# A change to a kernel

A Trainium2 kernel in raw Bass. Each change is traced through the code before it is run; then its result is given, and at the end why.

## The inputs

From the reference program:

~~~python
kernel_name = 'mk_vit_tower_d1_tok_img1024_r4_39790a'
~~~

The reference program's inputs, by name, type and shape:

~~~text
x: float32 [16, 3, 96, 96]
L0_tok_W: float32 [256, 768]
L0_tok_b: float32 [256]
L0_tok_cls_token: float32 [1, 1, 256]
L0_tok_pos_embed: float32 [1, 37, 256]
L0_attn_w_qkv: float32 [768, 256]
L0_attn_w_proj: float32 [256, 256]
L0_attn_b_proj: float32 [256]
L0_attn_q_gamma: float32 [16]
L0_attn_q_beta: float32 [16]
L0_attn_k_gamma: float32 [16]
L0_attn_k_beta: float32 [16]
L0_ffn_w_gate: int32 [768, 256]
L0_ffn_w_up: int32 [768, 256]
L0_ffn_w_down: int32 [256, 768]
~~~

## The kernel

This version passes the check below. Parts that the changes do not touch are left out, as marked.

~~~python
import math
from contextlib import ExitStack
import numpy as np
import concourse.bass as bass
from concourse import mybir
IMAGES, CHANNELS, SIDE, PATCH = 16, 3, 96, 16
GRID = SIDE // PATCH
TOK = GRID * GRID + 1
T = IMAGES * TOK
P = 128
DIM, HEADS, HD, HIDDEN = 256, 16, 16, 768
HALF = HD // 2
PATCH_DIM = CHANNELS * PATCH * PATCH
KP = PATCH_DIM // P
KD = DIM // P
KH = HIDDEN // P
TILES = [(a, min(P, T - a)) for a in range(0, T, P)]
NT = len(TILES)
PAIRS = IMAGES // 2
COLS = T // 2
EPS, EPS_HEAD = 1e-5, 1e-6
GUESS, GUESS_HEAD = 0.5 ** (1 / 3), (0.5 / HD) ** (1 / 3)
CODE_SCALE = 1.0 / 127.0
CH = P // HD
ROWS_HALF = P // 2
HALF_HEADS = ROWS_HALF // HD
SLOT_HEAD = [c * CH + r * HALF_HEADS + i for r in range(2) for c in range(2) for i in range(HALF_HEADS)]
REP = 3
GROUPS = 6
GROUP_HEAD = [0, 3, 6, 9, 12, 13]
VALUE_HEADS = [[3 * g + r for g in range(5)] + ([15] if r == 2 else []) for r in range(REP)]
HV = HD + 2
WIDE = [64, TOK + 1]
ROWS = 64 + WIDE[1]
K_RING = 3
VROW = TOK + 3
WTOK = TOK + 1
def _order(text):
    return [(w.rstrip("0123456789"), int(w[len(w.rstrip("0123456789")):])) for w in text.split()]
PE_ORDER = _order("""
embed0 embed1 embed2 embed3 norm0 qk0 v0 norm1 embed4 qk1 norm2 v1 norm3 rope0 qk2 v2 score0 qk3 rope1
shift0 norm4 v3 probT0 score1 qk4 shift1 rope2 mix0 score2 probT1 v4 shift2 attnT0 mix1 probT2 score3
attnT1 mix2 shift3 proj0 score4 probT3 rope3 attnT2 shift4 mix3 rope4 probT4 score5 attnT3 mix4 shift5
proj1 score6 probT5 attnT4 shift6 renorm0 mix5 probT6 score7 attnT5 mix6 shift7 proj2 probT7 attnT6
renorm1 mix7 proj3 attnT7 renorm2 proj4 ffn0 ffn1 renorm3 ffn2 ffn3 renorm4 ffn4 ffn5 ffn6 ffn7 ffn8
down0 down1 ffn9 step0 ffn10 step1 ffn11 step2 step3 step4 step5""")
ACT_ORDER = _order("""
embed0 embed1 scale0 embed2 norm0 embed3 keep0 scale1 qk0 scale2 v0 norm1 rms0 keep1 embed4 qk1 scale3
norm2 v1 keep2 norm3 scale4 qk2 v2 rms1 keep3 qk3 rms2 norm4 exp0 keep4 probT0 v3 exp1 qk4 probT1 rms3
exp2 attnT0 probT2 v4 rms4 attnT1 exp3 probT3 attnT2 exp4 probT4 attnT3 proj0 exp5 rescale0 probT5 exp6
renorm0 attnT4 probT6 proj1 attnT5 exp7 rescale1 probT7 attnT6 proj2 renorm1 rescale2 attnT7 renorm2
proj3 rescale3 proj4 gate0 gate1 renorm3 hid0 rescale4 gate2 hid1 gate3 renorm4 hid2 gate4 hid3 gate5
hid4 gate6 hid5 hid6 gate7 hid7 gate8 gate9 hid8 gate10 hid9 hid10 gate11 hid11""")
DVE_ORDER = _order("""
# ... lines 55 to 61 left out
POOL_ORDER = _order("""
beta0 cut0 add1 load0 load1 add2 cut1 load2 cut2 cut3 cut4 add4 cut5 cut6""")
EARLY = 4
WARM = 10
def build(nc, xwT, selT, tok_rows, wqkT, wvT, wpT, b_proj, gammas, betas, tab, tabT, maskT,
          wgT, wuT, wdT, out):
    f32, f32r = mybir.dt.float32, mybir.dt.float32r
    ALU, ACT, AX = mybir.AluOpType, mybir.ActivationFunctionType, mybir.AxisListType
    with ExitStack() as ctx:
        def sb(name, shape, dt=f32):
            return ctx.enter_context(nc.sbuf_tensor(name, shape, dt))
        def sem(name):
            return ctx.enter_context(nc.semaphore(name))
# ... lines 75 to 83 left out
        wqk_in = sb("wqk_in", [P, KD, 2 * DIM])
        wqk_mean = sb("wqk_mean", [P, KD, 2 * HEADS])
        wv_in = sb("wv_in", [P, KD, DIM])
        wp_in = sb("wp_in", [P, KD, DIM])
# ... lines 88 to 99 left out
        mask = sb("mask", [P, HALF_HEADS])
        ident = sb("ident", [P, P])
        h0 = sb("h0", [P, NT, DIM])
        x1 = sb("x1", [P, NT, DIM])
        stats, mv = sb("stats", [P, 2, NT, 6]), sb("mv", [P, 2, NT, 2])
        log_var, guess, newton, rstd, shift = (
            sb(name, [P, 2 * NT]) for name in ("log_var", "guess", "newton", "rstd", "shift"))
        consts = sb("consts", [P, 4])
        lnT = sb("lnT", [P, KD, T])
        lnT_hi, lnT_lo = sb("lnT_hi", [P, KD, T], f32r), sb("lnT_lo", [P, KD, T], f32r)
        square = sb("square", [P, 2, 2 * DIM])
        part_a, part_b = sb("part_a", [P, 2, 2 * DIM]), sb("part_b", [P, 2, 2 * DIM])
        qk = sb("qk", [P, 2, 2 * DIM])
        ssum, hlog, hguess = sb("ssum", [P, NT, 32]), sb("hlog", [P, NT, 32]), sb("hguess", [P, NT, 32])
        hnewton, hrstd = sb("hnewton", [P, NT, 32]), sb("hrstd", [P, NT, 32])
        qT, kT = sb("qT", [P, KD, T + 1]), sb("kT", [P, KD, T])
        k_heads = sb("k_heads", [P, K_RING, KD, HALF_HEADS, 2 * TOK])
        v_tok = sb("v_tok", [P, NT, REP, GROUPS, HV])
        v_rep = sb("v_rep", [P, PAIRS, 2, REP, GROUPS, HV])
        top = sb("top", [P, 2, HEADS], f32r)
        minus_ident = sb("minus_ident", [P, P], f32r)
        x_room = xw_in[:].rearrange("p k n -> p (k n)")
        prob = x_room[:, T:T + 2 * HEADS * VROW].rearrange("p (u n) -> p u n", u=2)
        room = T + 2 * HEADS * VROW
        probT = x_room[:, room:room + 2 * GROUPS * ROWS].rearrange("p (u g n) -> p u g n", u=2, g=GROUPS)
        rsum = sb("rsum", [P, 2, HEADS])
        attn = sb("attn", [P, 2, HEADS, HD])
        attnT = sb("attnT", [P, KD, T])
        room += 2 * GROUPS * ROWS
        ln = x_room[:, room:room + NT * DIM].rearrange("p (t n) -> p t n", t=NT)
        silu = x_room[:, 0:T].rearrange("p (u n) -> p u n", u=2)
        hid = x_room[:, T:2 * T].rearrange("p (u n) -> p u n", u=2)
        res = h0
        ps = ctx.enter_context(nc.psum_tensor("ps", [P, 8, 512], f32))
        patch_in = [sem(f"patch_in{k}") for k in range(KP)]
        warm_made = sem("warm_made")
        rows_loaded, wqk_loaded = sem("rows_loaded"), sem("wqk_loaded")
        wv_loaded, wp_loaded, tab_loaded = sem("wv_loaded"), sem("wp_loaded"), sem("tab_loaded")
        ffn_loaded = [sem(f"ffn_loaded{k}") for k in range(3)]
        ident_made, padded, ones_made = sem("ident_made"), sem("padded"), sem("ones_made")
        pads_made = sem("pads_made")
        minus_made = sem("minus_made")
        sel_hi_made, rows_lo_made = sem("sel_hi_made"), sem("rows_lo_made")
        patch_hi, patch_lo = sem("patch_hi"), sem("patch_lo")
        wqk_meaned, wqk_centred = sem("wqk_meaned"), sem("wqk_centred")
        rope_made, tabs_step, beta_made = sem("rope_made"), sem("tabs_step"), sem("beta_made")
        embedded, h0_kept, stat_step, guess_step, newton_step, rstd_made, shift_made = map(
            sem, ["embedded", "h0_kept", "stat_step", "guess_step", "newton_step", "rstd_made", "shift_made"])
        normed, lnT_in, lnT_kept, lnT_hi_made, lnT_split = map(
            sem, ["normed", "lnT_in", "lnT_kept", "lnT_hi_made", "lnT_split"])
        qk_in, squared, summed, hguess_step, hnewton_step, hrstd_made = map(
            sem, ["qk_in", "squared", "summed", "hguess_step", "hnewton_step", "hrstd_made"])
        consts_made = sem("consts_made")
        heads_cut = [sem(f"heads_cut{p}") for p in range(PAIRS)]
        parts_added = [sem(f"parts_added{t}") for t in range(NT)]
        parts_made, roped = sem("parts_made"), sem("roped")
        qkT_in, q_ready, k_ready = sem("qkT_in"), sem("q_ready"), sem("k_ready")
        v_in, v_kept = sem("v_in"), sem("v_kept")
        v_spread = [sem(f"v_spread{p}") for p in range(PAIRS)]
        scored, topped, shifted, prob_made = map(sem, ["scored", "topped", "shifted", "prob_made"])
        probT_in, probT_kept, mixed, rsum_made, attn_made = map(
            sem, ["probT_in", "probT_kept", "mixed", "rsum_made", "attn_made"])
        attnT_in, attnT_kept = map(sem, ["attnT_in", "attnT_kept"])
        projected, x1_made = sem("projected"), sem("x1_made")
        gate_in, up_in, silu_made, hid_made, hid_hi_made, hid_split = map(
            sem, ["gate_in", "up_in", "silu_made", "hid_made", "hid_hi_made", "hid_split"])
        down_in = [sem(f"down_in{t}") for t in range(NT)]
        res_made, stored = sem("res_made"), sem("stored")
        SCORE_BANK, PT_BANK, MIX_BANK = 0, 2, 4
        LN_BANK, QK_BANK, VT_BANK = 5, 6, 7
        NORM_BANK = [LN_BANK, VT_BANK]
        GATE_BANK, UP_BANK = [2, 3], [0, 1]
        DOWN_BANK = [4, 5, 6, 7, 4]
        def ahead(stage, other):
            return sum(name == stage for name, _ in PE_ORDER[:PE_ORDER.index(other)])
        attnT_bank = ps[:, LN_BANK, 0:KD * P].rearrange("p (c j n) -> p c j n", c=KD, j=2)[:, :, :, 0:TOK]
        def attnT_of(p):
            return attnT[:, :, 2 * p * TOK:2 * (p + 1) * TOK].rearrange("p c (j n) -> p c j n", j=2)
        def tile_for(tokens):
            return -(-tokens // P)
        def spreads(p):
            for b in (2 * p, 2 * p + 1):
                for t in range(b * TOK // P, tile_for(b * TOK + VROW)):
                    lo, hi = max(b * TOK, t * P), min(b * TOK + VROW, t * P + P)
                    for r in range(REP):
                        yield b, t, r, lo, hi
        def add_parts(queue, engine, t):
            n = TILES[t][1]
            queue.wait_ge(parts_made, 3 * (t + 1))
            engine.tensor_tensor(out=part_a[0:n, t % 2, :], in0=part_a[0:n, t % 2, :],
                                 in1=part_b[0:n, t % 2, :], op=ALU.add).then_inc(parts_added[t], 1)
        def cut_heads(queue, engine, p):
            queue.wait_ge(k_ready, tile_for(2 * (p + 1) * TOK))
            if p >= K_RING:
                queue.wait_ge(scored, p - K_RING + 1)
            engine.tensor_tensor(
                out=k_heads[:, p % K_RING],
                in0=kT[:, :, None, 2 * p * TOK:2 * (p + 1) * TOK].broadcast_to([P, KD, HALF_HEADS, 2 * TOK]),
                in1=mask[:, None, :, None].broadcast_to([P, KD, HALF_HEADS, 2 * TOK]),
                op=ALU.mult).then_inc(heads_cut[p], 1)
        block = ctx.enter_context(nc.Block())
        @block.sync
        def _(sp):
# ... lines 203 to 215 left out
            sp.wait_ge(ones_made, 3)
            for p in range(PAIRS):
                sp.wait_ge(v_kept, 2 * tile_for((2 * p + 1) * TOK + VROW))
                for b, t, r, lo, hi in spreads(p):
                    k = r * VROW + lo - b * TOK
                    sp.dma_start(v_rep[k:k + hi - lo, p, b % 2, r, :, :],
                                 v_tok[lo - t * P:hi - t * P, t, r, :, :]).then_inc(v_spread[p], 16)
# ... lines 223 to 227 left out
        def _(pool):
            nc.gpsimd.memset(ident[:], 0.0).then_inc(ident_made, 1)
            pool.wait_ge(ident_made, 1)
            nc.gpsimd.affine_select(out=ident[:], in_=ident[:], compare_op=ALU.not_equal, fill=1.0,
                                    base=0, pattern=[[-1, P]], channel_multiplier=1).then_inc(ident_made, 1)
            pool.wait_ge(ident_made, 2)
            nc.gpsimd.tensor_scalar(minus_ident[:], ident[:], -1.0, None, ALU.mult).then_inc(minus_made, 1)
            for i, c in enumerate((EPS, math.log(GUESS), EPS_HEAD, math.log(GUESS_HEAD))):
                nc.gpsimd.memset(consts[:, i:i + 1], c).then_inc(consts_made, 1)
            nc.gpsimd.memset(one_row[:], 1.0).then_inc(padded, 1)
            nc.gpsimd.memset(qT[:, :, T:T + 1], 0.0).then_inc(padded, 1)
            nc.gpsimd.memset(v_tok[:, :, :, :, 0:HD], 0.0).then_inc(ones_made, 1)
            nc.gpsimd.memset(v_tok[:, :, :, :, HD:HV], 1.0).then_inc(ones_made, 1)
            nc.gpsimd.memset(v_rep[:], 0.0).then_inc(ones_made, 1)
            pool.wait_ge(patch_lo, KP)
            probs = prob.rearrange("p u (h k) -> p (u h) k", k=VROW)
            nc.gpsimd.memset(probs[:, :, TOK:VROW], 0.0).then_inc(pads_made, 1)
            pool.wait_ge(tab_loaded, 80)
            nc.gpsimd.tensor_tensor(out=rope_a[:], in0=tab_sb[:, 0],
# ... lines 247 to 251 left out
            for j in range(2):
                for w in range(2):
                    nc.gpsimd.tensor_scalar(bT[:, j, w, :], tabT_sb[:, j, w, :], bet[:, j, w:w + 1],
                                            None, ALU.mult).then_inc(tabs_step, 1)
            pool.wait_ge(tabs_step, 4)
            nc.gpsimd.tensor_tensor(out=betaT[:], in0=bT[:, 0], in1=bT[:, 1],
                                    op=ALU.add).then_inc(tabs_step, 1)
            def spread_beta():
                pool.wait_ge(tabs_step, 5)
                nc.gpsimd.tensor_copy(beta_all[:], betaT[:, :, None, :].broadcast_to([P, 2, IMAGES, TOK])
                                      ).then_inc(beta_made, 1)
            def load_ffn(i):
                if i == 0:
                    for load in patch_in:
                        pool.wait_ge(load, 16)
                dst, src = [(wg, wgT), (wu, wuT), (wd, wdT)][i]
                pool.dma_start(dst[:], src).then_inc(ffn_loaded[i], 16)
# ... lines 269 to 278 left out
        def _(act):
            nc.scalar.preload_act_table_set("natural_log_exp_and_others")
            act.wait_ge(rows_loaded, 32)
            nc.scalar.copy(rows_hi[:], rows_in[:]).then_inc(sel_hi_made, 1)
            nc.scalar.copy(sel[:], sel_in[:]).then_inc(sel_hi_made, 1)
            for k in range(KP):
                act.wait_ge(patch_in[k], 16)
                nc.scalar.copy(xw_hi[:, k, :], xw_in[:, k, :]).then_inc(patch_hi, 1)
            def guess_rstd(which, t):
                n, i = TILES[t][1], which * NT + t
                act.wait_ge(stat_step, 2 * i + 2)
                nc.scalar.activation(log_var[0:n, i:i + 1], mv[0:n, which, t, 1:2], ACT.Ln,
                                     bias=consts[0:n, 0:1]).then_inc(guess_step, 1)
                act.wait_ge(guess_step, 2 * i + 1)
                nc.scalar.activation(guess[0:n, i:i + 1], log_var[0:n, i:i + 1], ACT.Exp, scale=-0.5,
                                     bias=consts[0:n, 1:2]).then_inc(guess_step, 1)
            def apply_norm(which, t, src):
                n, i = TILES[t][1], which * NT + t
                act.wait_ge(shift_made, i + 1)
                if i == 0:
                    act.wait_ge(patch_lo, KP)
                nc.scalar.activation(ln[0:n, t, :], src, ACT.Identity, bias=shift[0:n, i:i + 1],
                                     scale=rstd[0:n, i:i + 1]).then_inc(normed, 1)
            def keep_h0(t):
                n = TILES[t][1]
                act.wait_ge(stat_step, 2 * t + 1)
                nc.scalar.copy(h0[0:n, t, :], ps[0:n, t, 0:DIM]).then_inc(h0_kept, 1)
            def keep_lnT(t):
                a, n = TILES[t]
                act.wait_ge(lnT_in, t + 1)
                nc.scalar.activation(lnT[:, :, a:a + n],
                                     ps[:, NORM_BANK[0], 0:KD * n].rearrange("p (c n) -> p c n", c=KD),
                                     ACT.Copy, scale=-1.0).then_inc(lnT_kept, 1)
            def lnT_upper(t):
                a, n = TILES[t]
                act.wait_ge(lnT_in, NT + t + 1)
                nc.scalar.activation(lnT_hi[:, :, a:a + n],
                                     ps[:, NORM_BANK[1], 0:KD * n].rearrange("p (c n) -> p c n", c=KD),
                                     ACT.Copy, scale=-1.0).then_inc(lnT_hi_made, 1)
            def squares(t):
                n = TILES[t][1]
                act.wait_ge(qk_in, t + 1)
                if t >= 2:
                    act.wait_ge(summed, t - 1)
                nc.scalar.activation(square[0:n, t % 2, :], ps[0:n, QK_BANK, :], ACT.Square
                                     ).then_inc(squared, 1)
            def values(t):
                n = TILES[t][1]
                act.wait_ge(v_in, t + 1)
                if t == 0:
                    act.wait_ge(ones_made, 3)
                for r0, r1, g, c0, c1 in ((0, 2, 5, 0, 160), (2, 3, 6, 160, 256)):
                    nc.scalar.copy(v_tok[0:n, t, r0:r1, 0:g, 0:HD],
                                   ps[0:n, VT_BANK, c0:c1].rearrange("p (r g d) -> p r g d", g=g, d=HD)
                                   ).then_inc(v_kept, 1)
            def guess_heads(t):
                n = TILES[t][1]
                act.wait_ge(summed, t + 1)
                nc.scalar.activation(hlog[0:n, t, :], ssum[0:n, t, :], ACT.Ln, scale=1.0 / HD,
                                     bias=consts[0:n, 2:3]).then_inc(hguess_step, 1)
                act.wait_ge(hguess_step, 2 * t + 1)
                nc.scalar.activation(hguess[0:n, t, :], hlog[0:n, t, :], ACT.Exp, scale=-0.5,
                                     bias=consts[0:n, 3:4]).then_inc(hguess_step, 1)
            def exponentials(p):
                act.wait_ge(shifted, p + 1)
                if p == 0:
                    act.wait_ge(pads_made, 1)
                if p >= 2:
                    act.wait_ge(probT_in, 2 * (p - 1))
                s = ps[0:ROWS, SCORE_BANK:SCORE_BANK + KD, 0:CH * WTOK].rearrange("p c (h k) -> p c h k", k=WTOK)
                nc.scalar.activation(prob[0:ROWS, p % 2, :].rearrange("p (c h k) -> p c h k", c=KD, k=VROW)[:, :, :, 0:TOK],
                                     s[:, :, :, 0:TOK], ACT.Exp).then_inc(prob_made, 1)
            def keep_attnT(p):
                act.wait_ge(attnT_in, p + 1)
                nc.scalar.copy(attnT_of(p), attnT_bank).then_inc(attnT_kept, 1)
            def keep_probT(p):
                if p >= 2:
                    act.wait_ge(mixed, p - 1)
                for i in range(2):
                    act.wait_ge(probT_in, 2 * p + i + 1)
                    nc.scalar.copy(probT[0:REP * VROW, p % 2, 3 * i:3 * i + 3, :],
                                   ps[0:REP * VROW, PT_BANK + i, 0:3 * ROWS].rearrange("p (g n) -> p g n", g=3)
                                   ).then_inc(probT_kept, 1)
            def hidden_upper(u):
                half, j = divmod(u, KH)
                act.wait_ge(hid_made, u + 1)
                nc.scalar.copy(hid_hi[:, j, half * COLS:(half + 1) * COLS], hid[:, u % 2, :]
                               ).then_inc(hid_hi_made, 1)
            def gates(u):
                act.wait_ge(gate_in, u + 1)
                if u == 0:
                    act.wait_ge(prob_made, PAIRS)
                if u >= 2:
                    act.wait_ge(hid_made, u - 1)
                nc.scalar.activation(silu[:, u % 2, :], ps[:, GATE_BANK[u % 2], 0:COLS], ACT.Silu,
                                     scale=CODE_SCALE).then_inc(silu_made, 1)
            steps = {"embed": lambda t: guess_rstd(0, t), "scale": lambda t: apply_norm(0, t, ps[0:TILES[t][1], t, 0:DIM]), "keep": keep_h0,
                     "norm": keep_lnT, "qk": squares, "v": values, "rms": guess_heads,
                     "exp": exponentials, "probT": keep_probT, "attnT": keep_attnT,
                     "proj": lambda t: guess_rstd(1, t),
                     "rescale": lambda t: apply_norm(1, t, x1[0:TILES[t][1], t, :]),
                     "renorm": lnT_upper, "gate": gates, "hid": hidden_upper}
            act.wait_ge(consts_made, 4)
            for stage, i in ACT_ORDER:
                steps[stage](i)
        @block.vector
        def _(dve):
            nc.vector.memset(warm[:], 1.0).then_inc(warm_made, 1)
            dve.wait_ge(sel_hi_made, 1)
            nc.vector.tensor_tensor(out=rows_lo[:], in0=rows_in[:], in1=rows_hi[:].bitcast(f32),
                                    op=ALU.subtract).then_inc(rows_lo_made, 1)
            for k in range(KP):
                dve.wait_ge(patch_hi, k + 1)
                nc.vector.tensor_tensor(out=xw_lo[:, k, :], in0=xw_in[:, k, :],
                                        in1=xw_hi[:, k, :].bitcast(f32), op=ALU.subtract
                                        ).then_inc(patch_lo, 1)
            wqk_heads = wqk_in[:].rearrange("p c (h d) -> p (c h) d", d=HD)
            means = wqk_mean[:].rearrange("p c h -> p (c h)")
            def centre_wqk(_):
                dve.wait_ge(wqk_loaded, 16)
                nc.vector.tensor_reduce(means, wqk_heads, AX.X, ALU.add).then_inc(wqk_meaned, 1)
                dve.wait_ge(wqk_meaned, 1)
                nc.vector.scalar_tensor_tensor(out=wqk_heads, in0=means[:, :, None].broadcast_to([P, KD * 2 * HEADS, HD]),
                                               scalar=-1.0 / HD, in1=wqk_heads, op0=ALU.mult, op1=ALU.add
                                               ).then_inc(wqk_centred, 1)
            def moments(which, t, src):
                n, i = TILES[t][1], which * NT + t
                nc.vector.bn_stats(stats[0:n, which, t, :], src).then_inc(stat_step, 1)
                dve.wait_ge(stat_step, 2 * i + 1)
                nc.vector.bn_aggr(mv[0:n, which, t, :], stats[0:n, which, t, :]).then_inc(stat_step, 1)
            def norm_scale(which, t):
                n, i = TILES[t][1], which * NT + t
                v, y, z = mv[0:n, which, t, 1:2], guess[0:n, i:i + 1], newton[0:n, i:i + 1]
                dve.wait_ge(guess_step, 2 * i + 2)
                nc.vector.tensor_tensor(out=z, in0=y, in1=y, op=ALU.mult).then_inc(newton_step, 1)
                dve.wait_ge(newton_step, 2 * i + 1)
                nc.vector.scalar_tensor_tensor(out=z, in0=v, scalar=EPS, in1=z, op0=ALU.add, op1=ALU.mult
                                               ).then_inc(newton_step, 1)
            def norm_shift(which, t):
                n, i = TILES[t][1], which * NT + t
                y, z, r = (a[0:n, i:i + 1] for a in (guess, newton, rstd))
                dve.wait_ge(newton_step, 2 * i + 2)
                nc.vector.scalar_tensor_tensor(out=r, in0=z, scalar=-3 * GUESS ** 2, in1=y,
                                               op0=ALU.add, op1=ALU.mult).then_inc(rstd_made, 1)
                dve.wait_ge(rstd_made, i + 1)
                nc.vector.scalar_tensor_tensor(out=shift[0:n, i:i + 1], in0=mv[0:n, which, t, 0:1],
                                               scalar=-1.0, in1=r, op0=ALU.mult,
                                               op1=ALU.mult).then_inc(shift_made, 1)
            def lnT_lower(t):
                a, n = TILES[t]
                dve.wait_ge(lnT_hi_made, t + 1)
                nc.vector.scalar_tensor_tensor(
                    out=lnT_lo[:, :, a:a + n], in0=ps[:, NORM_BANK[1], 0:KD * n].rearrange("p (c n) -> p c n", c=KD),
                    scalar=-1.0, in1=lnT_hi[:, :, a:a + n].bitcast(f32), op0=ALU.mult, op1=ALU.subtract
                    ).then_inc(lnT_split, 1)
            def sum_squares(t):
                n = TILES[t][1]
                dve.wait_ge(squared, t + 1)
                nc.vector.tensor_reduce(ssum[0:n, t, :],
                                        square[0:n, t % 2, :].rearrange("p (h d) -> p h d", d=HD),
                                        AX.X, ALU.add).then_inc(summed, 1)
            def rope_parts(t):
# ... lines 441 to 452 left out
                for s in range(2):
                    o, i = slice(s * HALF, (s + 1) * HALF), slice((1 - s) * HALF, (2 - s) * HALF)
                    nc.vector.tensor_tensor(out=b[:, :, :, o], in0=x[:, :, :, i],
                                            in1=rope_b[0:n, t, :, None, o].broadcast_to([n, 2, HEADS, HALF]),
                                            op=ALU.mult).then_inc(parts_made, 1)
            def head_scale(t):
                n = TILES[t][1]
                v, y, z = (a[0:n, t, :] for a in (ssum, hguess, hnewton))
                dve.wait_ge(hguess_step, 2 * t + 2)
                nc.vector.tensor_tensor(out=z, in0=y, in1=y, op=ALU.mult).then_inc(hnewton_step, 1)
                dve.wait_ge(hnewton_step, 2 * t + 1)
                nc.vector.scalar_tensor_tensor(out=z, in0=v, scalar=HD * EPS_HEAD, in1=z, op0=ALU.add,
                                               op1=ALU.mult).then_inc(hnewton_step, 1)
            def scale_heads(t):
                n = TILES[t][1]
                y, z, r = (a[0:n, t, :] for a in (hguess, hnewton, hrstd))
                dve.wait_ge(hnewton_step, 2 * t + 2)
                nc.vector.scalar_tensor_tensor(out=r, in0=z, scalar=-3 * HD * GUESS_HEAD ** 2, in1=y,
                                               op0=ALU.add, op1=ALU.mult).then_inc(hrstd_made, 1)
                dve.wait_ge(hrstd_made, t + 1)
                dve.wait_ge(parts_added[t], 1)
                if t >= 2:
                    dve.wait_ge(qkT_in, t - 1)
                nc.vector.tensor_tensor(
                    out=qk[0:n, t % 2, :].rearrange("p (h d) -> p h d", d=HD),
                    in0=part_a[0:n, t % 2, :].rearrange("p (h d) -> p h d", d=HD),
                    in1=r[:, :, None].broadcast_to([n, 2 * HEADS, HD]),
                    op=ALU.mult).then_inc(roped, 1)
            def keep_qkT(t):
                a, n = TILES[t]
                dve.wait_ge(qkT_in, t + 1)
                if t == 0:
                    dve.wait_ge(beta_made, 1)
                src = ps[:, VT_BANK, 0:4 * n].rearrange("p (w c n) -> p w c n", w=2, c=KD)
                beta = beta_all[:].rearrange("p w b k -> p w (b k)")
                for w, (dst, ready) in enumerate(((qT, q_ready), (kT, k_ready))):
                    nc.vector.tensor_tensor(out=dst[:, :, a:a + n],
                                            in0=beta[:, w:w + 1, a:a + n].broadcast_to([P, KD, n]),
                                            in1=src[:, w], op=ALU.subtract).then_inc(ready, 1)
            def residual(t):
                n = TILES[t][1]
                dve.wait_ge(projected, t + 1)
                if t == 0:
                    dve.wait_ge(h0_kept, NT)
                nc.vector.tensor_tensor(out=x1[0:n, t, :], in0=ps[0:n, QK_BANK, 0:DIM], in1=h0[0:n, t, :],
                                        op=ALU.add).then_inc(x1_made, 1)
                dve.wait_ge(x1_made, t + 1)
                moments(1, t, x1[0:n, t, :])
            def take_top(p):
                dve.wait_ge(scored, p + 1)
                s = ps[0:ROWS, SCORE_BANK:SCORE_BANK + KD, 0:CH * WTOK].rearrange("p c (h k) -> p c h k", k=WTOK)[:, :, :, 0:TOK]
                tops = top[0:ROWS, p % 2, :].rearrange("p (c h) -> p c h", c=KD)
                nc.vector.tensor_reduce(tops, s, AX.X, ALU.max).then_inc(topped, 1)
            def normalise(p):
                dve.wait_ge(mixed, p + 1)
                o = ps[0:ROWS, MIX_BANK, 0:HEADS * HV].rearrange("p (h d) -> p h d", d=HV)
                nc.vector.reciprocal(rsum[0:ROWS, p % 2, :], o[:, :, HD]).then_inc(rsum_made, 1)
                dve.wait_ge(rsum_made, p + 1)
                if p >= 2:
                    dve.wait_ge(attnT_in, p - 1)
                nc.vector.tensor_tensor(out=attn[0:ROWS, p % 2], in0=o[:, :, 0:HD],
                                        in1=rsum[0:ROWS, p % 2, :, None].broadcast_to([ROWS, HEADS, HD]),
                                        op=ALU.mult).then_inc(attn_made, 1)
            def hidden_lower(u):
                half, j = divmod(u, KH)
                cols = slice(half * COLS, (half + 1) * COLS)
                dve.wait_ge(hid_hi_made, u + 1)
                nc.vector.tensor_tensor(out=hid_lo[:, j, cols], in0=hid[:, u % 2, :],
                                        in1=hid_hi[:, j, cols].bitcast(f32), op=ALU.subtract
                                        ).then_inc(hid_split, 1)
            def result(t):
                n = TILES[t][1]
                dve.wait_ge(down_in[t], 1)
                nc.vector.scalar_tensor_tensor(out=res[0:n, t, :], in0=ps[0:n, DOWN_BANK[t], 0:DIM],
                                               scalar=CODE_SCALE, in1=x1[0:n, t, :],
                                               op0=ALU.mult, op1=ALU.add).then_inc(res_made, 1)
            def hidden(u):
                dve.wait_ge(silu_made, u + 1)
                dve.wait_ge(up_in, u + 1)
                if u == 0:
                    dve.wait_ge(probT_in, 2 * (PAIRS - 1))
                if u >= 2:
                    dve.wait_ge(hid_split, u - 1)
                nc.vector.scalar_tensor_tensor(out=hid[:, u % 2, :], in0=ps[:, UP_BANK[u % 2], 0:COLS],
                                               scalar=CODE_SCALE, in1=silu[:, u % 2, :],
                                               op0=ALU.mult, op1=ALU.mult).then_inc(hid_made, 1)
            def first_moments(t):
                dve.wait_ge(embedded, t + 1)
                moments(0, t, ps[0:TILES[t][1], t, 0:DIM])
            steps = {"embed": first_moments, "centre": centre_wqk,
                     "newton": lambda t: norm_scale(0, t), "scale": lambda t: norm_shift(0, t),
                     "squares": sum_squares, "parts": rope_parts,
                     "add": lambda t: add_parts(dve, nc.vector, t),
                     "cut": lambda p: cut_heads(dve, nc.vector, p), "rootms": head_scale, "rms": scale_heads, "rope": keep_qkT,
                     "top": take_top, "mix": normalise, "proj": residual,
                     "renewton": lambda t: norm_scale(1, t), "rescale": lambda t: norm_shift(1, t), "renorm": lnT_lower,
                     "up": hidden, "hid": hidden_lower, "down": result}
            for stage, i in DVE_ORDER:
                steps[stage](i)
        @block.tensor
        def _(pe):
            def split_product(dst, steps, first=True, last=True):
                for i, (lhs, rhs) in enumerate(steps):
                    m = nc.tensor.matmul(dst, lhs, rhs, start=first and i == 0,
                                         stop=last and i == len(steps) - 1)
                return m
            def embed_upper(t, k):
                a, n = TILES[t]
                pe.wait_ge(patch_hi, k + 1)
                split_product(ps[0:n, t, 0:DIM], [(x_hi[:, k, a:a + n], w_hi[:, k, :])], False, False)
            def embed_lower(t, k):
                a, n = TILES[t]
                pe.wait_ge(patch_lo, k + 1)
                return split_product(ps[0:n, t, 0:DIM], [(x_hi[:, k, a:a + n], w_lo[:, k, :]),
                                                         (x_lo[:, k, a:a + n], w_hi[:, k, :])], False, k == KP - 1)
            def embed_rows(t):
                a, n = TILES[t]
                pe.wait_ge(sel_hi_made, 2)
                pe.wait_ge(rows_lo_made, 1)
                split_product(ps[0:n, t, 0:DIM], [(sel[:, a:a + n], rows_hi[:]), (sel[:, a:a + n], rows_lo[:])],
                              True, False)
            def finish_embedding(t):
                for k in range(EARLY, KP):
                    embed_upper(t, k)
                    m = embed_lower(t, k)
                m.then_inc(embedded, 1)
            pe.wait_ge(warm_made, 1)
            for _ in range(WARM):
                nc.tensor.matmul(ps[:, VT_BANK, :], warm[:, 0:P], warm[:], start=True, stop=True)
            for t in range(NT):
                embed_rows(t)
# ... lines 584 to 604 left out
            def project_qk(t):
                a, n = TILES[t]
                pe.wait_ge(lnT_kept, t + 1)
                if t == 0:
                    pe.wait_ge(wqk_centred, 1)
                else:
                    pe.wait_ge(parts_made, 3 * t)
                split_product(ps[0:n, QK_BANK, :],
                              [(lnT[:, c, a:a + n], wqk_in[:, c, :]) for c in range(KD)]
                              ).then_inc(qk_in, 1)
            def project_v(t):
                a, n = TILES[t]
                pe.wait_ge(lnT_kept, t + 1)
                if t == 0:
                    pe.wait_ge(wv_loaded, 16)
                else:
                    pe.wait_ge(v_kept, 2 * t)
                if ahead("rope", ("v", t)):
                    pe.wait_ge(k_ready, ahead("rope", ("v", t)))
                split_product(ps[0:n, VT_BANK, 0:DIM],
                              [(lnT[:, c, a:a + n], wv_in[:, c, :]) for c in range(KD)]
                              ).then_inc(v_in, 1)
            def transpose_qk(t):
                n = TILES[t][1]
                pe.wait_ge(roped, t + 1)
                pe.wait_ge(v_kept, 2 * ahead("v", ("rope", t)))
                if t >= 1:
                    pe.wait_ge(k_ready, t)
                for w in range(4):
                    m = nc.tensor.transpose(ps[:, VT_BANK, w * n:(w + 1) * n],
                                            qk[0:n, t % 2, w * P:(w + 1) * P], ident[0:n, 0:n])
                m.then_inc(qkT_in, 1)
            def project_out(t):
                a, n = TILES[t]
                pe.wait_ge(attnT_kept, min(PAIRS, -(-(a + n) // (2 * TOK))))
                if t == 0:
                    pe.wait_ge(wp_loaded, 32)
                    pe.wait_ge(parts_made, 3 * NT)
                else:
                    pe.wait_ge(x1_made, t)
                steps = [(one_row[:, 0:n], bp_in[:])] + [(attnT[:, c, a:a + n], wp_in[:, c, :]) for c in range(KD)]
                split_product(ps[0:n, QK_BANK, 0:DIM], steps).then_inc(projected, 1)
            def score(p):
                pe.wait_ge(heads_cut[p], 1)
                pe.wait_ge(q_ready, tile_for(min(T, (2 * p + 1) * TOK + WIDE[1])))
                if p == 0:
                    pe.wait_ge(padded, 2)
# ... lines 652 to 654 left out
                for c in range(KD):
                    for j in range(2):
                        a = (2 * p + j) * TOK
                        for r in range(2):
                            rows = slice(r * ROWS_HALF, (r + 1) * ROWS_HALF)
                            cols = slice(c * HALF_HEADS * WTOK, (c + 1) * HALF_HEADS * WTOK)
                            dst = ps[64 * j:64 * j + WIDE[j], SCORE_BANK + r, cols].rearrange("p (h k) -> p h k", k=WTOK)
                            m = nc.tensor.matmul(dst[:, :, 0:TOK],
                                                 qT[rows, c, a:a + WIDE[j]],
                                                 k_heads[rows, p % K_RING, c, :, j * TOK:(j + 1) * TOK],
                                                 start=c == 0, stop=True, skip_group_check=True)
                m.then_inc(scored, 1)
            def shift_scores(p):
                pe.wait_ge(topped, p + 1)
                if p == 0:
                    pe.wait_ge(minus_made, 1)
                for r in range(2):
                    tops = top[0:ROWS, p % 2, r * CH:(r + 1) * CH]
                    m = nc.tensor.matmul(ps[0:ROWS, SCORE_BANK + r, 0:CH * WTOK], minus_ident[0:ROWS, 0:ROWS],
                                         tops[:, :, None].broadcast_to([ROWS, CH, WTOK]), start=False, stop=True,
                                         skip_group_check=True)
                m.then_inc(shifted, 1)
            def transpose_prob(p):
                pe.wait_ge(prob_made, p + 1)
                if p == 0:
                    pe.wait_ge(h0_kept, PT_BANK + 2)
                for g in range(GROUPS):
                    if p >= 1 and g % 3 == 0:
                        pe.wait_ge(probT_kept, 2 * (p - 1) + g // 3 + 1)
                    a = GROUP_HEAD[g] * VROW
                    m = nc.tensor.transpose(ps[0:REP * VROW, PT_BANK + g // 3, (g % 3) * ROWS:(g % 3 + 1) * ROWS],
                                            prob[0:ROWS, p % 2, a:a + REP * VROW], ident[0:ROWS, 0:ROWS])
                    if g % 3 == 2:
                        m.then_inc(probT_in, 1)
            def mix(p):
                pe.wait_ge(probT_kept, 2 * (p + 1))
                pe.wait_ge(v_spread[p], 16 * len(list(spreads(p))))
                if p == 0:
                    pe.wait_ge(h0_kept, MIX_BANK + 1)
                else:
                    pe.wait_ge(attn_made, p)
                for g in range(GROUPS):
                    for j in range(2):
                        q = slice(64 * j, 64 * j + WIDE[j])
                        if g < GROUPS - 1:
                            cols = slice(g * REP * HV, (g + 1) * REP * HV)
                            v = v_rep[0:REP * VROW, p, j, :, g, :]
                        else:
                            cols = slice(15 * HV, 16 * HV)
                            v = v_rep[0:REP * VROW, p, j, REP - 1, g, :]
                        m = nc.tensor.matmul(ps[q, MIX_BANK, cols], probT[0:REP * VROW, p % 2, g, q], v,
                                             start=True, stop=True)
                m.then_inc(mixed, 1)
            def transpose_attn(p):
                pe.wait_ge(attn_made, p + 1)
                if p == 0:
                    pe.wait_ge(lnT_kept, NT)
                else:
                    pe.wait_ge(attnT_kept, p)
                flat = attn[0:ROWS, p % 2].rearrange("p h d -> p (h d)")
                for c in range(KD):
                    m = nc.tensor.transpose(ps[:, LN_BANK, c * P:c * P + ROWS],
                                            flat[:, c * P:(c + 1) * P], ident[0:ROWS, 0:ROWS])
                m.then_inc(attnT_in, 1)
            def gate_up(u):
                half, j = divmod(u, KH)
                pe.wait_ge(lnT_split, tile_for((half + 1) * COLS))
                cols, units = slice(half * COLS, (half + 1) * COLS), slice(j * P, (j + 1) * P)
                if u == 0:
                    pe.wait_ge(ffn_loaded[0], 16)
                    pe.wait_ge(ffn_loaded[1], 16)
                    pe.wait_ge(probT_kept, 2 * PAIRS)
                    pe.wait_ge(prob_made, PAIRS)
                if u >= 2:
                    pe.wait_ge(silu_made, u - 1)
                split_product(ps[:, GATE_BANK[u % 2], 0:COLS],
                              [(wg[:, c, units], x[:, c, cols]) for c in range(KD) for x in (lnT_hi, lnT_lo)]
                              ).then_inc(gate_in, 1)
                if u >= 2:
                    pe.wait_ge(hid_made, u - 1)
                split_product(ps[:, UP_BANK[u % 2], 0:COLS],
                              [(wu[:, c, units], x[:, c, cols]) for c in range(KD) for x in (lnT_hi, lnT_lo)]
                              ).then_inc(up_in, 1)
            def down_product(t, units, last):
                a, n = TILES[t]
                return split_product(ps[0:n, DOWN_BANK[t], 0:DIM],
                                     [(h[:, j, a:a + n], wd[:, j, :]) for j in units for h in (hid_hi, hid_lo)],
                                     units[0] == 0, last)
            def down(t):
                pe.wait_ge(hid_split, KH)
                if t == 0:
                    pe.wait_ge(ffn_loaded[2], 16)
                    pe.wait_ge(attn_made, PAIRS)
                    pe.wait_ge(attnT_kept, PAIRS)
                down_product(t, range(KH), True).then_inc(down_in[t], 1)
            def down_step(j):
                pe.wait_ge(hid_split, KH + j + 1)
                if j == 0:
                    pe.wait_ge(x1_made, NT)
                    pe.wait_ge(lnT_split, NT)
                    pe.wait_ge(res_made, 1)
                for t in range(2, NT):
                    m = down_product(t, [j], j == KH - 1)
                    if j == KH - 1:
                        m.then_inc(down_in[t], 1)
            steps = {"embed": finish_embedding, "norm": lambda t: transpose_ln(0, t), "qk": project_qk,
                     "v": project_v, "rope": transpose_qk, "score": score, "shift": shift_scores, "probT": transpose_prob,
                     "mix": mix, "attnT": transpose_attn, "proj": project_out,
                     "renorm": lambda t: transpose_ln(1, t), "ffn": gate_up, "down": down,
# ... lines 764 to 766 left out
def _chunks(a):
    k = a.shape[0] // P
    return np.ascontiguousarray(a.reshape(k, P, -1).transpose(1, 0, 2))
def _rotary():
    inv = (1.0 / np.float32(10000.0) ** (np.arange(HALF, dtype=np.float32) / np.float32(HALF))).astype(np.float32)
    freq = np.outer(np.arange(TOK, dtype=np.float32), inv).astype(np.float32)
    cos = np.cos(np.concatenate([freq, freq], -1))
    sin = np.sin(np.concatenate([-freq, freq], -1))
    scale = np.float32(HD ** -0.5)
    return np.stack([np.stack([cos * scale, cos]), np.stack([sin * scale, sin])]).astype(np.float32)
def kernel(x, L0_tok_W, L0_tok_b, L0_tok_cls_token, L0_tok_pos_embed, L0_attn_w_qkv, L0_attn_w_proj,
# ... lines 778 to 784 left out
    cols = np.zeros((PATCH_DIM, IMAGES, TOK), f)
# ... lines 786 to 800 left out
    tabT = np.tile(rot.transpose(3, 0, 1, 2), (P // HD, 1, 1, 1))
# ... lines 802 to 805 left out
    betas = np.tile(np.stack([np.stack(b, -1), np.stack([v[swap] for v in b], -1)], 1), (P // HD, 1, 1))
    arrays = {
# ... lines 808 to 818 left out
        "maskT": np.tile(np.repeat(np.eye(HALF_HEADS, dtype=f), HD, axis=0), (2, 1)),
# ... lines 820 to 825 left out
    for name, a in arrays.items():
        a = np.ascontiguousarray(a)
        given[f"in_{name}"] = a
        args[name] = nc.dram_tensor(f"in_{name}", a.shape, mybir.dt.from_np(a.dtype), kind="ExternalInput").ap()
    out = nc.dram_tensor("out", (T, DIM), mybir.dt.float32, kind="ExternalOutput").ap()
# ... lines 831 to 834 left out
~~~

## The check

Each version is built for the chip and then run in the instruction-level simulator with its race detector on. The run must end, and the outputs must be finite and agree with the reference within bounds. A version can fail by a data race, a semaphore race, a deadlock, NaN or inf, wrong values, a read of memory that it has not written, or a refusal by the build. The simulator fills memory that was never written with NaN and refuses most reads of bytes that still belong to an earlier tile. The race detector takes semaphore waits and drains, with what follows from them, as order. Queue order serves between TensorE's matmuls and transposes, except in the row-tile case below; on another engine it does not order a compute instruction's write after an earlier compute instruction's read, whatever the distance. It also counts as data races, when nothing orders them, two engines on one PSUM bank and 32-partition quadrant, reads included; two matmuls from different row tiles of one tiling mode into one bank and quadrant; and two Pool instructions in which different Q7 cores both read or both write the same 16 partitions, the cores being counted from each operand's start partition. A wait on an engine's compute instruction covers its earlier compute instructions. Most reads of SBUF or PSUM bytes last written under another tensor's name are refused, padding included.

## Change 1, to the kernel above

~~~diff
--- before.py
+++ after.py
@@ -32,6 +32,7 @@
 HV = HD + 2
 WIDE = [64, TOK + 1]
 ROWS = 64 + WIDE[1]
+USED = 64 + TOK
 K_RING = 3
 VROW = TOK + 3
 WTOK = TOK + 1
@@ -121,11 +122,11 @@
         x_room = xw_in[:].rearrange("p k n -> p (k n)")
         prob = x_room[:, T:T + 2 * HEADS * VROW].rearrange("p (u n) -> p u n", u=2)
         room = T + 2 * HEADS * VROW
-        probT = x_room[:, room:room + 2 * GROUPS * ROWS].rearrange("p (u g n) -> p u g n", u=2, g=GROUPS)
+        probT = x_room[:, room:room + 4 * GROUPS * TOK].rearrange("p (u n) -> p u n", u=2)
         rsum = sb("rsum", [P, 2, HEADS])
         attn = sb("attn", [P, 2, HEADS, HD])
         attnT = sb("attnT", [P, KD, T])
-        room += 2 * GROUPS * ROWS
+        room += 4 * GROUPS * TOK
         ln = x_room[:, room:room + NT * DIM].rearrange("p (t n) -> p t n", t=NT)
         silu = x_room[:, 0:T].rearrange("p (u n) -> p u n", u=2)
         hid = x_room[:, T:2 * T].rearrange("p (u n) -> p u n", u=2)
@@ -344,7 +345,7 @@
                 if p == 0:
                     act.wait_ge(pads_made, 1)
                 if p >= 2:
-                    act.wait_ge(probT_in, 2 * (p - 1))
+                    act.wait_ge(probT_in, p - 1)
                 s = ps[0:ROWS, SCORE_BANK:SCORE_BANK + KD, 0:CH * WTOK].rearrange("p c (h k) -> p c h k", k=WTOK)
                 nc.scalar.activation(prob[0:ROWS, p % 2, :].rearrange("p (c h k) -> p c h k", c=KD, k=VROW)[:, :, :, 0:TOK],
                                      s[:, :, :, 0:TOK], ACT.Exp).then_inc(prob_made, 1)
@@ -355,10 +356,10 @@
                 if p >= 2:
                     act.wait_ge(mixed, p - 1)
                 for i in range(2):
-                    act.wait_ge(probT_in, 2 * p + i + 1)
-                    nc.scalar.copy(probT[0:REP * VROW, p % 2, 3 * i:3 * i + 3, :],
-                                   ps[0:REP * VROW, PT_BANK + i, 0:3 * ROWS].rearrange("p (g n) -> p g n", g=3)
-                                   ).then_inc(probT_kept, 1)
+                    if i == 0:
+                        act.wait_ge(probT_in, p + 1)
+                    nc.scalar.copy(probT[0:REP * VROW, p % 2, i * GROUPS * TOK:(i + 1) * GROUPS * TOK],
+                                   ps[0:REP * VROW, PT_BANK + i, 0:GROUPS * TOK]).then_inc(probT_kept, 1)
             def hidden_upper(u):
                 half, j = divmod(u, KH)
                 act.wait_ge(hid_made, u + 1)
@@ -505,13 +506,13 @@
                 nc.vector.tensor_reduce(tops, s, AX.X, ALU.max).then_inc(topped, 1)
             def normalise(p):
                 dve.wait_ge(mixed, p + 1)
-                o = ps[0:ROWS, MIX_BANK, 0:HEADS * HV].rearrange("p (h d) -> p h d", d=HV)
-                nc.vector.reciprocal(rsum[0:ROWS, p % 2, :], o[:, :, HD]).then_inc(rsum_made, 1)
+                o = ps[0:USED, MIX_BANK, 0:HEADS * HV].rearrange("p (h d) -> p h d", d=HV)
+                nc.vector.reciprocal(rsum[0:USED, p % 2, :], o[:, :, HD]).then_inc(rsum_made, 1)
                 dve.wait_ge(rsum_made, p + 1)
                 if p >= 2:
                     dve.wait_ge(attnT_in, p - 1)
-                nc.vector.tensor_tensor(out=attn[0:ROWS, p % 2], in0=o[:, :, 0:HD],
-                                        in1=rsum[0:ROWS, p % 2, :, None].broadcast_to([ROWS, HEADS, HD]),
+                nc.vector.tensor_tensor(out=attn[0:USED, p % 2], in0=o[:, :, 0:HD],
+                                        in1=rsum[0:USED, p % 2, :, None].broadcast_to([USED, HEADS, HD]),
                                         op=ALU.mult).then_inc(attn_made, 1)
             def hidden_lower(u):
                 half, j = divmod(u, KH)
@@ -530,7 +531,7 @@
                 dve.wait_ge(silu_made, u + 1)
                 dve.wait_ge(up_in, u + 1)
                 if u == 0:
-                    dve.wait_ge(probT_in, 2 * (PAIRS - 1))
+                    dve.wait_ge(probT_in, PAIRS)
                 if u >= 2:
                     dve.wait_ge(hid_split, u - 1)
                 nc.vector.scalar_tensor_tensor(out=hid[:, u % 2, :], in0=ps[:, UP_BANK[u % 2], 0:COLS],
@@ -678,14 +679,15 @@
                 pe.wait_ge(prob_made, p + 1)
                 if p == 0:
                     pe.wait_ge(h0_kept, PT_BANK + 2)
+                if p >= 1:
+                    pe.wait_ge(probT_kept, 2 * p)
                 for g in range(GROUPS):
-                    if p >= 1 and g % 3 == 0:
-                        pe.wait_ge(probT_kept, 2 * (p - 1) + g // 3 + 1)
                     a = GROUP_HEAD[g] * VROW
-                    m = nc.tensor.transpose(ps[0:REP * VROW, PT_BANK + g // 3, (g % 3) * ROWS:(g % 3 + 1) * ROWS],
-                                            prob[0:ROWS, p % 2, a:a + REP * VROW], ident[0:ROWS, 0:ROWS])
-                    if g % 3 == 2:
-                        m.then_inc(probT_in, 1)
+                    for j in range(2):
+                        rows = slice(64 * j, 64 * j + TOK)
+                        m = nc.tensor.transpose(ps[0:REP * VROW, PT_BANK + j, g * TOK:(g + 1) * TOK],
+                                                prob[rows, p % 2, a:a + REP * VROW], ident[rows, rows])
+                m.then_inc(probT_in, 1)
             def mix(p):
                 pe.wait_ge(probT_kept, 2 * (p + 1))
                 pe.wait_ge(v_spread[p], 16 * len(list(spreads(p))))
@@ -695,14 +697,15 @@
                     pe.wait_ge(attn_made, p)
                 for g in range(GROUPS):
                     for j in range(2):
-                        q = slice(64 * j, 64 * j + WIDE[j])
+                        wide, at = (ROWS_HALF, TOK)[j], (j * GROUPS + g) * TOK
+                        q = slice(64 * j, 64 * j + wide)
                         if g < GROUPS - 1:
                             cols = slice(g * REP * HV, (g + 1) * REP * HV)
                             v = v_rep[0:REP * VROW, p, j, :, g, :]
                         else:
                             cols = slice(15 * HV, 16 * HV)
                             v = v_rep[0:REP * VROW, p, j, REP - 1, g, :]
-                        m = nc.tensor.matmul(ps[q, MIX_BANK, cols], probT[0:REP * VROW, p % 2, g, q], v,
+                        m = nc.tensor.matmul(ps[q, MIX_BANK, cols], probT[0:REP * VROW, p % 2, at:at + wide], v,
                                              start=True, stop=True)
                 m.then_inc(mixed, 1)
             def transpose_attn(p):
@@ -711,10 +714,10 @@
                     pe.wait_ge(lnT_kept, NT)
                 else:
                     pe.wait_ge(attnT_kept, p)
-                flat = attn[0:ROWS, p % 2].rearrange("p h d -> p (h d)")
+                flat = attn[0:USED, p % 2].rearrange("p h d -> p (h d)")
                 for c in range(KD):
-                    m = nc.tensor.transpose(ps[:, LN_BANK, c * P:c * P + ROWS],
-                                            flat[:, c * P:(c + 1) * P], ident[0:ROWS, 0:ROWS])
+                    m = nc.tensor.transpose(ps[:, LN_BANK, c * P:c * P + USED],
+                                            flat[:, c * P:(c + 1) * P], ident[0:USED, 0:USED])
                 m.then_inc(attnT_in, 1)
             def gate_up(u):
                 half, j = divmod(u, KH)
~~~

### Trace

1. The diff, hunk by hunk.
- `USED = 64 + TOK` = 101; `ROWS` stays 102.
- `probT` becomes flat, two slots of 2·6·37 = 444 floats. `ln` moves down from 3096 to 2760 in `x_room`.
- `exponentials` waits `probT_in` at p-1.
- `keep_probT` waits p+1 once, then copies 222 columns from each of banks 2 and 3.
- `normalise` works on 101 rows of bank 4, `rsum` and `attn`.
- `hidden` at u=0 waits `probT_in` at PAIRS.
- `transpose_prob` transposes 37 rows per image, image j into bank 2+j, with one increment per pair and one wait on `probT_kept`.
- `mix` slices flat `probT`, with widths 64 and 37.
- `transpose_attn` uses 101 rows.

2. Layout of `x_room`. T = 592 and VROW = 40, so `prob` covers 592 to 1872. `probT` covers 1872 to 1872 + 888 = 2760, and `ln` covers 2760 to 4040 (5·256 floats). Formerly `ln` ended at 4376, so the new end fits inside the same tensor. All views carry the name `xw_in`. Could `ln` at its new place overwrite patch data still being read? `apply_norm` has `act.wait_ge(patch_lo, KP)` at i=0, and each `patch_lo` follows DVE's `patch_hi` wait, so both the ACT and DVE reads of all chunks are done. `silu` and `hid` end at 1184 and do not reach `probT` or `ln`.

3. Transpose shapes. For j=0 the operand is `prob[0:37, u, a:a+120]` with `ident[0:37, 0:37]`; for j=1 it is rows 64:101 with `ident[64:101, 64:101]`, which is again an identity since the diagonal runs through. The greatest a is 13·40 = 520, and 520 + 120 = 640 is the end of the slot. The output is `ps[0:120, 2+j, g*37:(g+1)*37]`, whose last column is 222, under 512. Partition 64 is a legal row start; 37 rows fit a 64-row tile. Operands are fp32, as is PSUM.
Who wrote the input? `exponentials` writes rows 0:102 for the 37 keys of each head, and the pool memset `probs[:, :, TOK:VROW]` fills the three pads on all partitions. The ACT wait on `pads_made` precedes `prob_made`, so PE inherits both.

4. Row tiles. The j=0 transposes sit on row tile 0 and the j=1 ones on row tile 64, in one mode. Do they meet in a bank? The bank index is `PT_BANK + j`: tile 0 writes only bank 2 and tile 64 only bank 3, in every group and every pair. The Trainium skill's PSUM page names two row tiles in one bank and quadrant as the collision, and that does not arise. Older users of banks 2 and 3 are the embedding matmuls, read out before `pe.wait_ge(h0_kept, PT_BANK + 2)`. `keep3` comes after `scale3` on ACT, and `keep_h0` waits for bn_stats, so DVE's reads are also covered.

5. Does the single increment cover both tiles? It sits on g=5, j=1, the last transpose. The Trainium skill's TensorE page reports that matmuls finish in program order, so one increment on the last packed tile is sound. The check also lets a wait on an engine's compute instruction cover its earlier compute instructions. Hence `probT_in` = p+1 means twelve finished transposes.

6. Semaphore values.
- `keep_probT`, p=0: waits 1; the i=1 copy inherits it. p=3: waits 4. p=7: waits 8. Each pair adds 2 to `probT_kept`.
- `transpose_prob`, p=1: waits `probT_kept` 2; p=7: 14. Both copies of the previous pair are then done, so neither bank is still being read.
- `exponentials`, p=2: waits 1, pair 0's transposes finished, slot 0 free; p=7 waits 6, which includes pair 5 in slot 1.
- `hidden`, u=0: waits 8, all transposes done before `hid` overwrites 592:1184 of `prob`.
No unchanged printed wait on `probT_in` remains on the old scale.

7. Can the coarser waits deadlock? At pair 0, ACT's probT0 needs PE's probT0, which needs exp0 and keep3; both come earlier in `ACT_ORDER`. PE's work before probT0 needs ACT work such as v2 and norm4, also earlier than ACT's probT0; PE's v3 waits `v_kept` at 6, met by v2. For probT1, PE needs ACT's probT0 copies, and mix0 before it in `PE_ORDER` already needs them. At the end, `hidden` 0 follows ffn0, which itself waits for `probT_kept` 16, so the value 8 is already implied. No cycle appears.

8. The copies. Bank 2+i columns 0:222 go to `probT` at i·222, so image j, group g lies at (j·6 + g)·37, equal to `at` in `mix`. Every column read was written by six adjacent transposes on partitions 0:120. A slot is rewritten only after `mixed` ≥ p-1: p=2 waits 1 (mix0), p=7 waits 6 (mix5).

9. `mix` with j=0 takes 64 columns from g·37. For g=0 that is 0:64, meaning 37 true queries and 27 columns of group 1. For g=5 it is 185:249, passing 222 into image 1's group 0. Is that written? `pe.wait_ge(probT_kept, 2 * (p + 1))` requires both copies, and 249 < 444. For j=1, g=5 the slice is 407:444, exactly the end.
The output for j=0 fills partitions 0:64, with 37:63 holding values not needed; j=1 fills 64:101. Columns reach 15·18 + 18 = 288, and the groups overlap in none.

10. Could rows 37:63 yield inf through `reciprocal`? Their sum columns add probabilities of another group's heads over a 40-row block of `v_rep`. Those rows are max-shifted exponentials, so each 37-key sum is near 1 or above, and the pad rows contribute zero. The ones column is 1 on token rows. The result is finite and positive. The borrowed group 4 or 5 blocks are full heads as well.
True rows keep their own blocks: group 5 uses block 2, head 15, in column 15.

11. `normalise` reads 0:101, all written by `mix`; `rsum` and `attn` are written on 0:101 before their reads there. `transpose_attn` with 101 rows writes columns c·128 to c·128+101. `attnT_bank` reads 0:37 and 64:101 of each block, whose end 64 + 37 = 101 is exactly covered. The unused 102nd row is not read later.

12. Does anything still need 102 rows? `take_top`, `shift_scores` and `exponentials` keep `ROWS`, and `score` still writes 38 rows for j=1. The f32r operand `minus_ident` therefore keeps its even width. The odd sizes 37 and 101 occur only on plain fp32 operands. Part of `score` and the body of `transpose_ln` are left out; no changed line depends on what is hidden beyond `ln`'s moved base.

13. Weighing. The riskiest new access is the pair of row-tiled transposes, closed by `PT_BANK + j`, which gives each row tile its own bank. Next is the 64-wide `probT` slice that runs into the neighbour's columns, closed by the wait for both copies. No fault was found. The remaining doubt is a builder check on a transpose starting at partition 64. The forecast is a pass.

Verdict before the run: it passes the check (chance of passing: 88 in 100).

### Result

The version passed the check. It also gave the right result on a Trainium2 chip.

## Why change 1 passed

A near version failed with a data race:

~~~text
PsumBankConflict: PSUM bank conflict (core 0): PE WRITE(ps) and the earlier PE WRITE(ps) both use PSUM bank 5, partitions 0-31, and nothing orders them: the earlier instruction is PE instruction #219 and engine PE is only synchronized with PE instructions through #202. PSUM collision: two Tensor Engine matmuls from different row tiles (stationary operands at SBUF partitions 0 and 64, tiling mode 64x128) write the same PSUM bank quadrant (partitions 0-127 and 0-127) without ordering. The PE array runs different row tiles of one tiling mode concurrently; on trn2 this is NRT error 1004 (PSUM_COLLISION) at 4 or more fp32 columns per matmul and silently wrong sums at 1-2 columns.
[cut]
~~~

From that version to this one (the hunks that bear on the fault; 2 others are left out):

~~~diff
--- before.py
+++ after.py
@@ -174,5 +174,5 @@
         def ahead(stage, other):
             return sum(name == stage for name, _ in PE_ORDER[:PE_ORDER.index(other)])
-        attnT_bank = ps[:, LN_BANK, 0:KD * 2 * TOK].rearrange("p (c j n) -> p c j n", c=KD, j=2)
+        attnT_bank = ps[:, LN_BANK, 0:KD * P].rearrange("p (c j n) -> p c j n", c=KD, j=2)[:, :, :, 0:TOK]
         def attnT_of(p):
             return attnT[:, :, 2 * p * TOK:2 * (p + 1) * TOK].rearrange("p c (j n) -> p c j n", j=2)
@@ -716,10 +715,8 @@
                 else:
                     pe.wait_ge(attnT_kept, p)
-                flat = attn[:, p % 2].rearrange("p h d -> p (h d)")
+                flat = attn[0:USED, p % 2].rearrange("p h d -> p (h d)")
                 for c in range(KD):
-                    for j in range(2):
-                        rows = slice(64 * j, 64 * j + TOK)
-                        m = nc.tensor.transpose(ps[:, LN_BANK, (2*c+j)*TOK:(2*c+j+1)*TOK],
-                                                flat[rows, c * P:(c + 1) * P], ident[rows, rows])
+                    m = nc.tensor.transpose(ps[:, LN_BANK, c * P:c * P + USED],
+                                            flat[:, c * P:(c + 1) * P], ident[0:USED, 0:USED])
                 m.then_inc(attnT_in, 1)
             def gate_up(u):
~~~

The change turns each probability transpose into two, one per image, from SBUF partitions 0 and 64. Two row tiles of one mode can then be in flight at once, and the danger is that both write one PSUM bank. `ps[0:REP * VROW, PT_BANK + j, g * TOK:(g + 1) * TOK]` keeps image 0 in bank 2 and image 1 in bank 3, so the row tiles never meet. `transpose_attn` stays a single operand from partition 0: `flat = attn[0:USED, p % 2]` with `ident[0:USED, 0:USED]`, so one row tile writes bank 5.

The near version shows what this prevents. It also split `transpose_attn` by `rows = slice(64 * j, 64 * j + TOK)`, but sent both halves to `ps[:, LN_BANK, (2*c+j)*TOK:(2*c+j+1)*TOK]`. `LN_BANK` is 5, and the message names bank 5 with stationary operands at partitions 0 and 64 in mode 64x128. Of the two writes it numbers only the earlier, PE #219, so the pair is likely neighbouring j=0 and j=1 transposes. Disjoint columns did not help. The passing version spaces the images 64 columns apart instead, and `attnT_bank` reads `[:, :, :, 0:TOK]`.

The deciding rule stands in the message and in the Trainium skill's PSUM page: different row tiles of one tiling mode must not write one bank and quadrant unordered.

The trace in hindsight. The forecast was right. Step 4 decided it: it asked whether the two row tiles meet in a bank and closed that with `PT_BANK + j`. Step 11 recounted `transpose_attn` and `attnT_bank` correctly, but did not remark that the 101-row operand is one row tile, the point on which the near version failed. One detail of step 7 is false but harmless: no PE work before `probT0` needs ACT's norm4. PE's v3 waits for `lnT_kept` at 4, which norm3 meets, and ACT's norm4 itself waits for PE's norm4 through `lnT_in`; the conclusion that no cycle appears still holds. The layout (2760, 4040), the semaphore values and the slices 185:249 and 407:444 all recount. Step 12's reason about the even width of `minus_ident` rests on a rule that is not printed, though the line is unchanged. The pass settles step 13's doubt about a transpose starting at partition 64, and the chip run gave right results too.

To carry over. When a TensorE operation is split by start partition into several row tiles of one tiling mode, check that no two of them write one PSUM bank and quadrant unordered, for instance by giving each tile's output its own PSUM bank; disjoint columns within one bank and quadrant are not enough.
